# A change to a kernel

A Trainium2 kernel in Tile for eight cores. Each change is traced through the code before it is run; then its result is given, and at the end why.

## The inputs

From the reference program:

~~~python
kernel_name = 'mk_adj_resnorm_d4_adj_512_f62af0'
~~~

The reference program's inputs, by name, type and shape, before any split over the cores:

~~~text
x: bfloat16 [128, 64, 512]
adj: bfloat16 [128, 64, 64]
L0_gnn_Wv: bfloat16 [512, 512]
L0_gnn_bv: bfloat16 [512]
L0_gnn_aw: bfloat16 [1024, 1]
L0_gnn_ab: bfloat16 [1]
L0_gnn_Wk: bfloat16 [3, 512, 512]
L0_gnn_bk: bfloat16 [3, 512]
L1_gnn_W1: bfloat16 [512, 512]
L1_gnn_b1: bfloat16 [512]
L1_gnn_W2: bfloat16 [512, 512]
L1_gnn_b2: bfloat16 [512]
L1_gnn_W3: bfloat16 [512, 512]
L1_gnn_b3: bfloat16 [512]
L2_gnn_Wq_w: bfloat16 [512, 512]
L2_gnn_Wq_b: bfloat16 [512]
L2_gnn_Wk_w: bfloat16 [512, 512]
L2_gnn_Wk_b: bfloat16 [512]
L2_gnn_Wv_w: bfloat16 [512, 512]
L2_gnn_Wv_b: bfloat16 [512]
L3_gnn_W_qk: bfloat16 [128, 512]
L3_gnn_W_v: bfloat16 [512, 512]
~~~

## The kernel

This version passes the check below.

~~~python
from concourse import mybir
F32 = mybir.dt.float32
BF = mybir.dt.bfloat16
AF = mybir.ActivationFunctionType
OP = mybir.AluOpType
AX = mybir.AxisListType
ALL = ("core_a", "core_b", "hbm")
N_T = 8
G_T = 2
N_G = N_T // G_T
W_G = G_T * 128
def input_shard_spec():
    return {
        "x": (ALL, None, None),
        "adj": (ALL, None, None),
        "L2_gnn_Wq_w": (None, ("core_a", "core_b")),
        "L2_gnn_Wk_w": (None, "hbm"),
    }
def kernel(tc, ins, outs):
    nc = tc.nc
    out = outs[0]
    groups8 = [list(range(8))]
    V, S, P, T, SP = nc.vector, nc.scalar, nc.gpsimd, nc.tensor, nc.sync
    with (
        tc.sbuf_pool(name="wts", bufs=1) as wp,
        tc.sbuf_pool(name="act", bufs=2) as ap2,
        tc.sbuf_pool(name="tiles", bufs=4) as tp,
        tc.sbuf_pool(name="small", bufs=4) as sp,
        tc.psum_pool(name="big", bufs=6) as pb,
        tc.psum_pool(name="tiny", bufs=2) as pt,
    ):
        xrows = ins["x"].rearrange("g n d -> (g n) d")
        xT = [None] * N_G
        x_sb = [wp.tile([128, G_T, 512], BF, name=f"x_sb{g}") for g in range(N_G)]
        wk = [wp.tile([128, 4, 512], BF, name=f"wk{k}") for k in range(3)]
        early = wp.tile([128, 4096], BF, name="early", tag="sh0")
        wvT = early[:, 0:2048].rearrange("p (c o) -> p c o", c=4)
        wk_s = early[:, 2048:3072].rearrange("p (c o) -> p c o", c=4)
        wq_s = early[:, 3072:3584].rearrange("p (c o) -> p c o", c=4)
        w1 = wp.tile([128, 4, 512], BF, name="w1")
        w2 = wp.tile([128, 4, 512], BF, name="w2")
        w3 = wp.tile([128, 4, 512], BF, name="w3")
        wv2T = wp.tile([128, 4, 512], BF, name="wv2T")
        wqkT = wp.tile([128, 4, 128], BF, name="wqkT")
        wv3T = wp.tile([128, 4, 512], BF, name="wv3T")
        rows = wp.tile([12, 128], BF, name="rows")
        rows2 = wp.tile([12, 128], BF, name="rows2")
        a_c = wp.tile([128, N_T, 64], BF, name="a_c")
        early2 = wp.tile([128, 4096], BF, name="early2", tag="sh1")
        bk_b = early2[:, 0:1536].rearrange("p (k o) -> p k o", k=3)
        a_bd = early2[:, 1536:2560].rearrange("p (t n) -> p t n", t=N_T)
        bvrep = early2[:, 2560:3072].rearrange("p (c n) -> p c n", c=4)
        b3_b = wp.tile([128, 512], BF, name="b3_b")
        bv2_b = wp.tile([128, 512], BF, name="bv2_b")
        ab_b = wp.tile([128, 1], BF, name="ab_b")
        def wview(name):
            return ins[name].rearrange("(c p) o -> p c o", p=128)
        def wkview(k):
            return ins["L0_gnn_Wk"][k].rearrange("(c p) o -> p c o", p=128)
        def load_x(g):
            SP.dma_start(out=x_sb[g][:], in_=xrows[g * W_G : g * W_G + W_G, :].rearrange("(t p) d -> p t d", p=128))
        S.dma_start(out=rows[0:8, :], in_=ins["L0_gnn_aw"].rearrange("(s f) o -> s (f o)", f=128))
        load_x(0)
        S.dma_start(out=wk[2][:], in_=wkview(2))
        P.dma_start(out=rows[8:12, :], in_=ins["L0_gnn_bv"].rearrange("(s f) -> s f", f=128))
        load_x(1)
        SP.dma_start_transpose(out=wvT, in_=ins["L0_gnn_Wv"][:, :])
        P.dma_start(out=ab_b[:], in_=ins["L0_gnn_ab"][:].partition_broadcast(128))
        S.dma_start(out=a_c[:], in_=ins["adj"].rearrange("(t g) i j -> (g i) t j", g=2))
        load_x(2)
        load_x(3)
        for i, n in enumerate(["L1_gnn_b1", "L1_gnn_b2", "L2_gnn_Wq_b"]):
            P.dma_start(out=rows2[4 * i : 4 * i + 4, :], in_=ins[n].rearrange("(s f) -> s f", f=128))
        S.dma_start(out=wk[1][:], in_=wkview(1))
        SP.dma_start(out=wk[0][:], in_=wkview(0))
        SP.dma_start(out=bk_b, in_=ins["L0_gnn_bk"][:, :].partition_broadcast(128))
        SP.dma_start(out=w1[:], in_=wview("L1_gnn_W1"))
        SP.dma_start(out=b3_b[:], in_=ins["L1_gnn_b3"][:].partition_broadcast(128))
        SP.dma_start(out=w2[:], in_=wview("L1_gnn_W2"))
        SP.dma_start_transpose(out=wv2T[:], in_=ins["L2_gnn_Wv_w"][:, :])
        SP.dma_start_transpose(out=wqkT[:], in_=ins["L3_gnn_W_qk"][:, :])
        SP.dma_start_transpose(out=wv3T[:], in_=ins["L3_gnn_W_v"][:, :])
        SP.dma_start(out=wq_s, in_=wview("L2_gnn_Wq_w"))
        SP.dma_start(out=wk_s, in_=wview("L2_gnn_Wk_w"))
        SP.dma_start(out=w3[:], in_=wview("L1_gnn_W3"))
        SP.dma_start(out=bv2_b[:], in_=ins["L2_gnn_Wv_b"][:].partition_broadcast(128))
        ident = wp.tile([128, 128], BF, name="ident")
        identf = wp.tile([128, 128], F32, name="identf")
        ones = wp.tile([128, 128], BF, name="ones")
        mhalf = wp.tile([128, G_T], F32, name="mhalf")
        V.memset(ones[:], 1.0)
        P.affine_select(out=ident[:], in_=ones[:], pattern=[[-1, 128]], compare_op=OP.is_equal, fill=0.0, base=0, channel_multiplier=1)
        V.memset(mhalf[:], -0.5)
        V.tensor_copy(out=identf[:], in_=ident[:])
        t_bd = [wp.tile([128, 2 * G_T, 128], BF, name=f"t_bd{b}") for b in range(N_G // 2)]
        wt_bd = [wp.tile([128, G_T, 128], BF, name=f"wt_bd{g}") for g in range(N_G)]
        V.memset(a_bd, 0.0)
        for b in range(N_G // 2):
            V.memset(t_bd[b][:], 0.0)
        for g in range(N_G):
            V.memset(wt_bd[g][:], 0.0)
        cols = wp.tile([128, 12], BF, name="cols")
        colsf = wp.tile([128, 4], F32, name="colsf")
        cols2 = wp.tile([128, 12], BF, name="cols2")
        cols2f = wp.tile([128, 12], F32, name="cols2f")
        wva = wp.tile([128, 4, 2], BF, name="wva")
        cst = wp.tile([128, 1], F32, name="cst")
        def columns2():
            ps = pt.tile([128, 12], BF, name="tiny")
            T.transpose(ps[:], rows2[:], ident[0:12, 0:12])
            V.tensor_copy(out=cols2[:], in_=ps[:])
            V.tensor_copy(out=cols2f[:], in_=ps[:])
        def attention_vectors():
            ps = pt.tile([128, 12], BF, name="tiny")
            T.transpose(ps[:], rows[:], ident[0:12, 0:12])
            V.tensor_copy(out=cols[:], in_=ps[:])
            V.tensor_copy(out=colsf[:], in_=ps[:, 8:12])
            aw2 = cols[:, 0:8].rearrange("p (s c) -> p c s", s=2)
            for c in range(4):
                V.tensor_scalar(out=bvrep[:, c, :], in0=ones[:], scalar1=colsf[:, c : c + 1], scalar2=None, op0=OP.mult)
            wva_ps = pt.tile([128, 5, 2], F32, name="tiny")
            for ic in range(4):
                for c in range(4):
                    T.matmul(wva_ps[:, ic, :], lhsT=wvT[:, c, ic * 128 : ic * 128 + 128], rhs=aw2[:, c, :], start=c == 0, stop=c == 3)
            for c in range(4):
                T.matmul(wva_ps[:, 4, :], lhsT=bvrep[:, c, :], rhs=aw2[:, c, :], start=c == 0, stop=c == 3)
            V.tensor_copy(out=wva[:], in_=wva_ps[:, 0:4, :])
            V.tensor_reduce(out=cst[:], in_=wva_ps[:, 4, :], axis=AX.X, op=OP.add)
            V.tensor_tensor(out=cst[:], in0=cst[:], in1=ab_b[:], op=OP.add)
        for h in range(2):
            q = slice(64 * h, 64 * h + 64)
            P.tensor_copy(out=a_bd[q, :, q], in_=a_c[q, :, :])
        at_bd = wp.tile([128, N_T, 128], BF, name="at_bd")
        def adj_t():
            at_ps = pb.tile([128, N_T, 128], BF, name="big")
            for t in range(N_T):
                T.transpose(at_ps[:, t, :], a_bd[:, t, :], ident[:])
            V.tensor_copy(out=at_bd[:], in_=at_ps[:])
        bsum = wp.tile([128, 512], F32, name="bsum")
        P.tensor_tensor(out=bsum[:], in0=bk_b[:, 0, :], in1=bk_b[:, 1, :], op=OP.add)
        P.tensor_tensor(out=bsum[:], in0=bsum[:], in1=bk_b[:, 2, :], op=OP.add)
        def proj(ps, xt, k, w, first=True, last=True):
            for c in range(4):
                T.matmul(ps[:], lhsT=xt[:, c, k * 128 : k * 128 + 128], rhs=w[:, c, :], start=first and c == 0, stop=last and c == 3)
        def bank():
            return pb.tile([128, 512], F32, name="big")
        def keep(ps, name):
            t = tp.tile([128, 512], BF, name=name, tag="mid", bufs=10)
            S.copy(t[:], ps[:])
            return t
        def layernorm(rs, name):
            mv = sp.tile([128, G_T, 2], F32, name="mv")
            for k, r in enumerate(rs):
                st = sp.tile([128, 6], F32, name="st")
                V.bn_stats(out=st[:], in_=r[:])
                V.bn_aggr(out=mv[:, k, :], in_=st[:])
            rstd = sp.tile([128, G_T], F32, name="rstd")
            P.tensor_scalar(out=rstd[:], in0=mv[:, :, 1], scalar1=1e-5, scalar2=None, op0=OP.add)
            nb = sp.tile([128, 1], F32, name="nb")
            P.tensor_scalar(out=nb[:], in0=mv[:, 0, 0:1], scalar1=-1.0, scalar2=None, op0=OP.mult)
            P.tensor_tensor(out=rstd[:], in0=rstd[:], in1=mhalf[:], op=OP.pow)
            P.tensor_tensor(out=nb[:], in0=nb[:], in1=rstd[:, 0:1], op=OP.mult)
            ys = [tp.tile([128, 512], BF, name=name, tag="xr", bufs=16) for _ in rs]
            S.activation(ys[0][:], rs[0][:], AF.Identity, bias=nb[:], scale=rstd[:, 0:1])
            V.tensor_scalar(out=ys[1][:], in0=rs[1][:], scalar1=mv[:, 1, 0:1], scalar2=rstd[:, 1:2], op0=OP.subtract, op1=OP.mult)
            return ys
        def rtile():
            return tp.tile([128, 512], F32, name="r", bufs=6)
        def transposed(xs, name, eng, tag="fT", bufs=8):
            dst = ap2.tile([128, 4, W_G], BF, name=name, tag=tag, bufs=bufs)
            for k, x in enumerate(xs):
                ps = pt.tile([128, 4, 128], BF, name="tiny")
                for c in range(4):
                    T.transpose(ps[:, c, :], x[:, c * 128 : c * 128 + 128], ident[:])
                if eng is S:
                    S.copy(dst[:, :, k * 128 : k * 128 + 128], ps[:])
                else:
                    V.tensor_copy(out=dst[:, :, k * 128 : k * 128 + 128], in_=ps[:])
            return dst
        T_B = 2 * G_T
        tb = {}
        def transition_scores(b):
            s_ps = pt.tile([128, T_B, 2], F32, name="tiny")
            for k in range(T_B):
                for c in range(4):
                    T.matmul(s_ps[:, k, :], lhsT=xT[2 * b + k // G_T][:, c, k % G_T * 128 : k % G_T * 128 + 128], rhs=wva[:, c, :], start=c == 0, stop=c == 3)
            s_sb = sp.tile([128, T_B, 2], F32, name="s_sb", bufs=2)
            V.tensor_copy(out=s_sb[:], in_=s_ps[:])
            dj = sp.tile([128, T_B, 128], BF, name="dj", bufs=1)
            for k in range(T_B):
                if k % 2:
                    S.mul(dj[:, k, :], ident[:], s_sb[:, k, 0:1])
                else:
                    V.tensor_scalar(out=dj[:, k, :], in0=ident[:], scalar1=s_sb[:, k, 0:1], scalar2=None, op0=OP.mult)
            si = sp.tile([128, T_B], F32, name="si", bufs=2)
            V.tensor_scalar(out=si[:], in0=s_sb[:, :, 1], scalar1=cst[:], scalar2=None, op0=OP.add)
            tb[b] = dj, si
        def transition_softmax(b):
            dj, si = tb[b]
            e_ps = pb.tile([128, T_B, 128], F32, name="big")
            T.matmul(e_ps[:], lhsT=ones[:], rhs=dj[:], start=True, stop=True)
            e = sp.tile([128, T_B, 64], F32, name="eb", bufs=1)
            for h in range(2):
                q = slice(64 * h, 64 * h + 64)
                V.tensor_tensor(out=e[q, :, :], in0=e_ps[q, :, q], in1=si[q, :].unsqueeze(2).to_broadcast([64, T_B, 64]), op=OP.add)
            V.scalar_tensor_tensor(out=e[:], in0=e[:], scalar=0.2, in1=e[:], op0=OP.mult, op1=OP.max)
            S.activation(e[:], e[:], AF.Exp)
            V.tensor_tensor(out=e[:], in0=e[:], in1=a_c[:, b * T_B : b * T_B + T_B, :], op=OP.mult)
            rsum = sp.tile([128, T_B], F32, name="rsum", bufs=2)
            V.tensor_reduce(out=rsum[:], in_=e[:], axis=AX.X, op=OP.add)
            V.tensor_scalar(out=rsum[:], in0=rsum[:], scalar1=1e-12, scalar2=None, op0=OP.add)
            V.reciprocal(out=rsum[:], in_=rsum[:])
            for h in range(2):
                q = slice(64 * h, 64 * h + 64)
                V.tensor_tensor(out=t_bd[b][q, :, q], in0=e[q, :, :], in1=rsum[q, :].unsqueeze(2).to_broadcast([64, T_B, 64]), op=OP.mult)
        def transition_t(b):
            tt_ps = pt.tile([128, T_B, 128], BF, name="tiny")
            for k in range(T_B):
                T.transpose(tt_ps[:, k, :], t_bd[b][:, k, :], ident[:])
            tt = ap2.tile([128, T_B, 128], BF, name="tt", bufs=2)
            S.copy(tt[:], tt_ps[:])
            for g in range(2):
                tt_bd[2 * b + g] = tt[:, g * G_T : g * G_T + G_T, :]
        tt_bd = [None] * N_G
        KS = range(G_T)
        def l0_t(g):
            xT[g] = transposed([x_sb[g][:, k, :] for k in KS], "xT", V if g % 2 else S, "xT", N_G)
        u2, u1, x1 = {}, {}, {}
        def l0_u2(g, k):
            ps = bank()
            proj(ps, xT[g], k, wk[2])
            u2[g, k] = keep(ps, "u2")
        def l0_u1(g, k):
            ps = bank()
            proj(ps, xT[g], k, wk[1], last=False)
            T.matmul(ps[:], lhsT=tt_bd[g][:, k, :], rhs=u2[g, k][:], start=False, stop=True)
            u1[g, k] = keep(ps, "u1")
        def l0_h(g):
            rs = []
            for k in KS:
                ps = bank()
                proj(ps, xT[g], k, wk[0], last=False)
                T.matmul(ps[:], lhsT=tt_bd[g][:, k, :], rhs=u1[g, k][:], start=False, stop=True)
                h = rtile()
                V.tensor_tensor(out=h[:], in0=ps[:], in1=bsum[:], op=OP.add)
                V.scalar_tensor_tensor(out=h[:], in0=h[:], scalar=0.0, in1=x_sb[g][:, k, :], op0=OP.max, op1=OP.add)
                rs.append(h)
            x1[g] = layernorm(rs, "x1")
        zT, y1T, y2T, s2, s3, xb, x2 = ({} for _ in range(7))
        def feat(name):
            return ap2.tile([128, 4, W_G], BF, name=name, tag="fT", bufs=8)
        def biased(xs, row):
            res = []
            for x in xs:
                b = tp.tile([128, 512], F32, name="xb", bufs=6)
                P.tensor_tensor(out=b[:], in0=x[:], in1=row[:], op=OP.add)
                res.append(b)
            return res
        def l1_z(g):
            zT[g] = feat("zT")
            for k in KS:
                ps = pb.tile([128, 4, 128], F32, name="big")
                for c in range(4):
                    T.matmul(ps[:, c, :], lhsT=x1[g][k][:, c * 128 : c * 128 + 128], rhs=at_bd[:, g * G_T + k, :], start=True, stop=True)
                S.copy(zT[g][:, :, k * 128 : k * 128 + 128], ps[:])
            xb[g] = biased(x1[g], b3_b)
        def l1_y1(g):
            y1T[g] = feat("y1T")
            for o2 in range(2):
                ps = pb.tile([128, 2, W_G], F32, name="big")
                for o in range(2):
                    oc = 2 * o2 + o
                    for c in range(4):
                        T.matmul(ps[:, o, :], lhsT=w1[:, c, oc * 128 : oc * 128 + 128], rhs=zT[g][:, c, :], start=c == 0, stop=c == 3)
                for o in range(2):
                    oc = 2 * o2 + o
                    S.activation(y1T[g][:, oc, :], ps[:, o, :], AF.Relu, bias=cols2f[:, oc : oc + 1])
        def l1_s2(g, k):
            ps = bank()
            proj(ps, y1T[g], k, w2)
            s2[g, k] = keep(ps, "s2")
        def l1_y2(g):
            y2T[g] = feat("y2T")
            for o2 in range(2):
                ps = pb.tile([128, 2, W_G], F32, name="big")
                for o in range(2):
                    oc = 2 * o2 + o
                    for k in KS:
                        T.matmul(ps[:, o, k * 128 : k * 128 + 128], lhsT=s2[g, k][:, oc * 128 : oc * 128 + 128], rhs=at_bd[:, g * G_T + k, :], start=True, stop=True)
                for o in range(2):
                    oc = 2 * o2 + o
                    V.tensor_scalar(out=y2T[g][:, oc, :], in0=ps[:, o, :], scalar1=cols2f[:, 4 + oc : 5 + oc], scalar2=0.0, op0=OP.add, op1=OP.max)
        def l1_s3(g, k):
            ps = bank()
            proj(ps, y2T[g], k, w3)
            s3[g, k] = keep(ps, "s3")
        def l1_out(g):
            rs = []
            for k in KS:
                ps = bank()
                T.matmul(ps[:], lhsT=at_bd[:, g * G_T + k, :], rhs=s3[g, k][:], start=True, stop=True)
                r = rtile()
                V.tensor_tensor(out=r[:], in0=ps[:], in1=xb[g][k][:], op=OP.add)
                rs.append(r)
            x2[g] = layernorm(rs, "x2")
        x2T, pT, x3T, v2, x3, pr, v3 = ({} for _ in range(7))
        def l2_t(g):
            x2T[g] = transposed(x2[g], "x2T", V)
            xb[g] = biased(x2[g], bv2_b)
        ex = {}
        def l2_p(g):
            m_all, cvec = ex["m"]
            pT[g] = feat("pT")
            for o2 in range(2):
                ps = pb.tile([128, 2, W_G], F32, name="big")
                for o in range(2):
                    oc = 2 * o2 + o
                    for c in range(4):
                        T.matmul(ps[:, o, :], lhsT=m_all[:, 2 * c + oc // 2, (oc % 2) * 128 : (oc % 2) * 128 + 128], rhs=x2T[g][:, c, :], start=c == 0, stop=c == 3)
                for o in range(2):
                    oc = 2 * o2 + o
                    S.activation(pT[g][:, oc, :], ps[:, o, :], AF.Identity, bias=cvec[:, oc : oc + 1])
        def l2_s(g):
            ps = pb.tile([128, G_T, 128], F32, name="big")
            for k in KS:
                for c in range(4):
                    T.matmul(ps[:, k, :], lhsT=x2T[g][:, c, k * 128 : k * 128 + 128], rhs=pT[g][:, c, k * 128 : k * 128 + 128], start=c == 0, stop=c == 3)
            e = sp.tile([128, G_T, 64], F32, name="e", bufs=2)
            for h in range(2):
                q = slice(64 * h, 64 * h + 64)
                S.activation(e[q, :, :], ps[q, :, q], AF.Exp)
                V.tensor_tensor(out=wt_bd[g][q, :, q], in0=e[q, :, :], in1=at_bd[q, g * G_T : g * G_T + G_T, q], op=OP.mult)
        def l2_v(g, k):
            ps = bank()
            proj(ps, x2T[g], k, wv2T)
            v2[g, k] = keep(ps, "v2")
        def l2_o(g):
            den = pt.tile([128, G_T], F32, name="tiny")
            for k in KS:
                T.matmul(den[:, k : k + 1], lhsT=wt_bd[g][:, k, :], rhs=ones[:, 0:1], start=True, stop=True)
            rden = sp.tile([128, G_T], F32, name="rden")
            V.reciprocal(out=rden[:], in_=den[:])
            rs = []
            for k in KS:
                ps = bank()
                T.matmul(ps[:], lhsT=wt_bd[g][:, k, :], rhs=v2[g, k][:], start=True, stop=True)
                r = rtile()
                V.scalar_tensor_tensor(out=r[:], in0=ps[:], scalar=rden[:, k : k + 1], in1=xb[g][k][:], op0=OP.mult, op1=OP.add)
                rs.append(r)
            x3[g] = layernorm(rs, "x3")
        def l3_t(g):
            x3T[g] = transposed(x3[g], "x3T", S)
        l3 = {}
        def l3_qk(g):
            qk = pb.tile([128, G_T, 128], F32, name="big")
            for k in KS:
                for c in range(4):
                    T.matmul(qk[:, k, :], lhsT=x3T[g][:, c, k * 128 : k * 128 + 128], rhs=wqkT[:, c, :], start=c == 0, stop=c == 3)
            kk = sp.tile([128, G_T, 64], BF, name="kk", bufs=2)
            qq = sp.tile([128, G_T, 64], F32, name="qq", bufs=2)
            V.tensor_copy(out=kk[:], in_=qk[:, :, 64:128])
            S.mul(qq[:], qk[:, :, 0:64], 0.125)
            l3[g] = qq, kk
        def l3_ak(g):
            qq, kk = l3[g]
            ak = pt.tile([128, G_T, 64], F32, name="tiny")
            for k in KS:
                T.matmul(ak[:, k, :], lhsT=at_bd[:, g * G_T + k, :], rhs=kk[:, k, :], start=True, stop=True)
            V.tensor_tensor(out=qq[:], in0=qq[:], in1=ak[:], op=OP.mult)
            w = sp.tile([128, G_T], F32, name="w")
            V.tensor_reduce(out=w[:], in_=qq[:], axis=AX.X, op=OP.add)
            l3[g] = w
        def l3_sm(g):
            wT = pt.tile([G_T, 128], F32, name="tiny")
            T.transpose(wT[:], l3[g][:], identf[:])
            mx = sp.tile([G_T, 2], F32, name="mx")
            wv = wT[:].rearrange("k (g n) -> k g n", g=2)
            V.tensor_reduce(out=mx[:], in_=wv, axis=AX.X, op=OP.max)
            ew = sp.tile([G_T, 2, 64], F32, name="ew")
            V.tensor_tensor(out=ew[:], in0=wv, in1=mx[:].unsqueeze(2).to_broadcast([G_T, 2, 64]), op=OP.subtract)
            S.activation(ew[:], ew[:], AF.Exp)
            sm = sp.tile([G_T, 2], F32, name="sm")
            V.tensor_reduce(out=sm[:], in_=ew[:], axis=AX.X, op=OP.add)
            V.reciprocal(out=sm[:], in_=sm[:])
            V.tensor_tensor(out=ew[:], in0=ew[:], in1=sm[:].unsqueeze(2).to_broadcast([G_T, 2, 64]), op=OP.mult)
            l3[g] = ew
        def l3_p(g):
            p_ps = pt.tile([128, G_T], F32, name="tiny")
            T.transpose(p_ps[:], l3[g][:].rearrange("k g n -> k (g n)"), identf[0:G_T, 0:G_T])
            pr[g] = sp.tile([128, G_T], F32, name="pr")
            V.tensor_copy(out=pr[g][:], in_=p_ps[:])
        every = []
        orows = out.rearrange("(r t g) n d -> t (g n) r d", r=8, t=N_T)
        def l3_v(g, k):
            v3[g, k] = bank()
            proj(v3[g, k], x3T[g], k, wv3T)
        def l3_o(g):
            rs = []
            for k in KS:
                r = rtile()
                V.scalar_tensor_tensor(out=r[:], in0=v3[g, k][:], scalar=pr[g][:, k : k + 1], in1=x3[g][k][:], op0=OP.mult, op1=OP.add)
                rs.append(r)
            for k, o in enumerate(layernorm(rs, "o")):
                t = g * G_T + k
                cc = ex["cc"]
                inc = cc.remote_dma_broadcast_einops(every[t][:], o[:], remote_sem=cc.sems[t], repeat="R p f -> S p R f")
                cc.wait_inc(cc.sems[t], inc, acquire=[every[t][:]])
                SP.dma_start(out=orows[t], in_=every[t][:])
        def exchange_m():
            m_mine = wp.tile([128, 260], BF, name="m_mine")
            m_all = wp.tile([128, 8, 260], BF, name="m_all")
            for i, w in enumerate((wvT, wv2T, wqkT, wv3T)):
                P.tensor_copy(out=m_all[:, i, 0:1], in_=w[:, 3, 127:128])
            m_ps = pb.tile([128, 256], F32, name="big")
            for c in range(4):
                T.matmul(m_ps[:], lhsT=wq_s[:, c, :], rhs=wk_s[:, c, :], start=c == 0, stop=c == 3)
            S.copy(m_mine[:, 0:256], m_ps[:])
            c_ps = pt.tile([128, 2], F32, name="tiny")
            for h in range(2):
                for c in range(4):
                    T.matmul(c_ps[:, h : h + 1], lhsT=wk_s[:, c, h * 128 : h * 128 + 128], rhs=cols2[:, 8 + c : 9 + c], start=c == 0, stop=c == 3)
            V.tensor_copy(out=m_mine[:, 256:258], in_=c_ps[:])
            V.tensor_tensor(out=m_mine[:, 258:260], in0=c_ps[:], in1=m_mine[:, 256:258], op=OP.subtract)
            with tc.collective(replica_groups=groups8, shared_outs=[m_all[:]], sems=1) as cc:
                inc = cc.remote_dma_broadcast_einops(m_all[:], m_mine[:], remote_sem=cc.sems[0], repeat="R p f -> S p R f")
                cc.wait_inc(cc.sems[0], inc, acquire=[m_all[:]])
            cvec = wp.tile([128, 2, 2], F32, name="cvec")
            P.tensor_tensor(out=cvec[:], in0=m_all[:, 0:2, 256:258], in1=m_all[:, 0:2, 258:260], op=OP.add)
            ex["m"] = m_all, cvec[:].rearrange("p a b -> p (a b)")
        pair = lambda f: lambda g: [f(g, k) for k in KS]
        u2_, u1_, s2_, s3_, v_, v3_ = map(pair, (l0_u2, l0_u1, l1_s2, l1_s3, l2_v, l3_v))
        order = [
            (l0_t, 0), (u2_, 0), (l0_t, 1), (attention_vectors,), (transition_scores, 0), (u2_, 1), (transition_softmax, 0),
            (l0_t, 2), (u2_, 2), (l0_t, 3), (transition_scores, 1), (transition_t, 0), (u1_, 0), (transition_softmax, 1), (u2_, 3), (l0_h, 0),
            (u1_, 1), (transition_t, 1), (l0_h, 1), (u1_, 2), (adj_t,), (columns2,), (u1_, 3),
            (l1_z, 0), (l1_y1, 0), (l0_h, 2), (l1_z, 1), (s2_, 0), (l1_y1, 1), (l0_h, 3), (exchange_m,),
            (l1_y2, 0), (l1_z, 2), (s2_, 1), (s3_, 0), (l1_y1, 2), (l1_y2, 1), (l1_out, 0), (l1_z, 3),
            (s2_, 2), (s3_, 1), (l2_t, 0), (l2_p, 0), (l1_y2, 2), (l1_out, 1), (l1_y1, 3), (v_, 0),
            (l2_s, 0), (s3_, 2), (l2_t, 1), (l2_o, 0), (s2_, 3), (l2_p, 1), (l1_out, 2), (l1_y2, 3),
            (v_, 1), (l2_s, 1), (l3_t, 0), (s3_, 3), (l3_qk, 0), (l2_o, 1), (l2_t, 2), (l3_ak, 0), (l2_p, 2), (l3_sm, 0), (v3_, 0), (l3_p, 0), (l3_o, 0),
            (l1_out, 3), (v_, 2), (l2_s, 2), (l3_t, 1), (l3_qk, 1), (l2_o, 2), (l2_t, 3), (l3_ak, 1), (l2_p, 3), (l3_sm, 1), (v3_, 1), (l3_p, 1), (l3_o, 1),
            (v_, 3), (l2_s, 3), (l3_t, 2), (l3_qk, 2), (l2_o, 3), (l3_ak, 2), (v3_, 2), (l3_sm, 2), (l3_p, 2), (l3_o, 2),
            (l3_t, 3), (l3_qk, 3), (l3_ak, 3), (v3_, 3), (l3_sm, 3), (l3_p, 3), (l3_o, 3),
        ]
        split = next(i for i, e in enumerate(order) if e[0] is l3_t)
        with tc.manual_schedule(engines={mybir.EngineType.PE}):
            for fn, *args in order[:split]:
                fn(*args)
        every += [wp.tile([128, 8, 512], BF, name=f"every{t}", tag=f"sh{t}" if t < 2 else f"every{t}") for t in range(N_T)]
        with tc.collective(replica_groups=groups8, shared_outs=[e[:] for e in every], sems=N_T) as cc:
            ex["cc"] = cc
            with tc.manual_schedule(engines={mybir.EngineType.PE}):
                for fn, *args in order[split:]:
                    fn(*args)
~~~

## The check

Each version is built for the chip and then run in the instruction-level simulator with its race detector on. The run must end, and the outputs must be finite and agree with the reference within bounds. A version can fail by a data race, a semaphore race, a deadlock, NaN or inf, wrong values, a read of memory that it has not written, or a refusal by the build. The simulator fills memory that was never written with NaN and refuses most reads of bytes that still belong to an earlier tile. Tile gives a tile its slot at its first write; tiles of one tag take their slots in the order in which the code first writes them, while other ready work may be reordered; a deadlock over slots is found when the kernel is built.

## Change 1, to the kernel above

~~~diff
--- before.py
+++ after.py
@@ -1,4 +1,5 @@
 from concourse import mybir
+from concourse.libnrt import PhysicalAddress, get_dma_mask_from_physical, logical_to_physical_core_id
 F32 = mybir.dt.float32
 BF = mybir.dt.bfloat16
 AF = mybir.ActivationFunctionType
@@ -16,6 +17,12 @@
         "L2_gnn_Wq_w": (None, ("core_a", "core_b")),
         "L2_gnn_Wk_w": (None, "hbm"),
     }
+def to_rank0(arm):
+    first = arm.logical - arm.logical % 8
+    phys = [logical_to_physical_core_id(first + r, arm.node_id_4, trn_type="TRN2") for r in range(8)]
+    masks = [get_dma_mask_from_physical(p, phys[0]) for p in phys]
+    assert phys[arm.logical % 8] == arm.pa.phys
+    return arm.logical % 8, PhysicalAddress.from_phys(phys[0]), masks
 def kernel(tc, ins, outs):
     nc = tc.nc
     out = outs[0]
@@ -33,7 +40,7 @@
         xT = [None] * N_G
         x_sb = [wp.tile([128, G_T, 512], BF, name=f"x_sb{g}") for g in range(N_G)]
         wk = [wp.tile([128, 4, 512], BF, name=f"wk{k}") for k in range(3)]
-        early = wp.tile([128, 4096], BF, name="early", tag="sh0")
+        early = wp.tile([128, 3584], BF, name="early", tag="sh0")
         wvT = early[:, 0:2048].rearrange("p (c o) -> p c o", c=4)
         wk_s = early[:, 2048:3072].rearrange("p (c o) -> p c o", c=4)
         wq_s = early[:, 3072:3584].rearrange("p (c o) -> p c o", c=4)
@@ -46,7 +53,7 @@
         rows = wp.tile([12, 128], BF, name="rows")
         rows2 = wp.tile([12, 128], BF, name="rows2")
         a_c = wp.tile([128, N_T, 64], BF, name="a_c")
-        early2 = wp.tile([128, 4096], BF, name="early2", tag="sh1")
+        early2 = wp.tile([128, 3584], BF, name="early2", tag="sh1")
         bk_b = early2[:, 0:1536].rearrange("p (k o) -> p k o", k=3)
         a_bd = early2[:, 1536:2560].rearrange("p (t n) -> p t n", t=N_T)
         bvrep = early2[:, 2560:3072].rearrange("p (c n) -> p c n", c=4)
@@ -400,12 +407,22 @@
                 r = rtile()
                 V.scalar_tensor_tensor(out=r[:], in0=v3[g, k][:], scalar=pr[g][:, k : k + 1], in1=x3[g][k][:], op0=OP.mult, op1=OP.add)
                 rs.append(r)
-            for k, o in enumerate(layernorm(rs, "o")):
+            os = layernorm(rs, "o")
+            cc = ex["cc"]
+            for arm in tc.SwitchCoreId([mybir.EngineType.Pool], n=256):
+                r, dst, masks = to_rank0(arm)
+                if r == 0:
+                    cc.wait_entry_barrier(synchronizes=[every[g * G_T + k][:] for k in KS])
+                for k, o in enumerate(os):
+                    t = g * G_T + k
+                    if r:
+                        cc.remote_dma(every[t][:, r - 1, :], o[:], remote_sem=cc.sems[t], pid=dst.pnc, routing_id=dst.rid, dma_engine_mask=masks[r])
+                    else:
+                        cc.wait_inc(cc.sems[t], sum(m.bit_count() for m in masks[1:]), acquire=[every[t][:]])
+            for k, o in enumerate(os):
                 t = g * G_T + k
-                cc = ex["cc"]
-                inc = cc.remote_dma_broadcast_einops(every[t][:], o[:], remote_sem=cc.sems[t], repeat="R p f -> S p R f")
-                cc.wait_inc(cc.sems[t], inc, acquire=[every[t][:]])
-                SP.dma_start(out=orows[t], in_=every[t][:])
+                SP.dma_start(out=orows[t][:, 0, :], in_=o[:])
+                SP.dma_start(out=orows[t][:, 1:8, :], in_=every[t][:])
         def exchange_m():
             m_mine = wp.tile([128, 260], BF, name="m_mine")
             m_all = wp.tile([128, 8, 260], BF, name="m_all")
@@ -446,7 +463,7 @@
         with tc.manual_schedule(engines={mybir.EngineType.PE}):
             for fn, *args in order[:split]:
                 fn(*args)
-        every += [wp.tile([128, 8, 512], BF, name=f"every{t}", tag=f"sh{t}" if t < 2 else f"every{t}") for t in range(N_T)]
+        every += [wp.tile([128, 7, 512], BF, name=f"every{t}", tag=f"sh{t}" if t < 2 else f"every{t}") for t in range(N_T)]
         with tc.collective(replica_groups=groups8, shared_outs=[e[:] for e in every], sems=N_T) as cc:
             ex["cc"] = cc
             with tc.manual_schedule(engines={mybir.EngineType.PE}):
~~~

### Trace

1. The hunks in order.
 - The import adds `PhysicalAddress`, `get_dma_mask_from_physical` and `logical_to_physical_core_id`.
 - `to_rank0(arm)` returns the rank in the group of eight, the address of rank 0 and eight DMA masks.
 - `early` (tag `sh0`) goes from 4096 to 3584 columns.
 - `early2` (tag `sh1`) does the same.
 - `l3_o` loses the broadcast, the wait on every core and the full store. It gains a Pool switch over core ids: ranks 1 to 7 send `o` to rank 0, and rank 0 waits. Two SP stores per `t` then follow outside the switch.
 - `every[t]` goes from `[128, 8, 512]` to `[128, 7, 512]`.

2. Do the views of `early` still fit? `wvT` takes 0 to 2048, `wk_s` 2048 to 3072 and `wq_s` 3072 to 3584, so the last one ends exactly at the new width. In `early2`, `bk_b` ends at 1536, `a_bd` at 2560 and `bvrep` at 3072. The new `every` row is 7 * 512 = 3584 elements, 7168 bytes, equal to the shrunken partners under `sh0` and `sh1`. Space falls by 1 KiB per partition for each of the eight slots. No overflow arises here.

3. Are the store shapes right? `orows` is `t (g n) r d`, so `orows[t]` is `[128, 8, 512]`. `orows[t][:, 0, :]` is `[128, 512]`, as `o` is. `orows[t][:, 1:8, :]` is `[128, 7, 512]`, as `every[t]` is. The two DRAM ranges are disjoint for each `t`, so the two stores have no write conflict. Both sides of each store are BF16 in SBUF against the same output as before, so the dtype treatment does not change.

4. The send, by hand. On g=0, k=0, t=0, rank 1 writes `every[0][:, 0, :]` on rank 0, rank 4 writes `every[0][:, 3, :]`, and rank 7 writes `every[0][:, 6, :]`. Index `r - 1` runs 0 to 6 within seven rows. On g=3, k=1, t=7, the same holds with `cc.sems[7]`. Row `r - 1` of `every[t]` is stored at output row block `r`, since the slice starts at 1. On rank 0 the result therefore has its own `o` at r=0 and peer r at position r, which is the order that the broadcast form stored.

5. Semaphore arithmetic. Rank 0 waits for `sum(m.bit_count() for m in masks[1:])`, seven masks, one per sender, and each sender passes `masks[r]` from the same function. Can the wait be met early by other increments? In this collective `cc.sems[t]` belongs to one `t`, and only the seven senders increment it on rank 0, so the sum needs all of them. The Trainium skill's DMA page says each participating engine's last descriptor posts its own strongly ordered increment after its data, so a count per engine is consistent with a full total. How `remote_dma` turns a mask into increments is in lines not printed.

6. May a sender write rank 0's `every[0]` while rank 0 still reads `early` in slot `sh0`? Last readers of `early` lie in `attention_vectors` and `exchange_m`, both before the split. Rank 0 calls `cc.wait_entry_barrier(synchronizes=...)` for tiles 2g and 2g+1. Whether `remote_dma` holds the sender on that barrier is not printed. Rank 0 sends nothing, so the explicit call on its arm is plausibly the matching half. No fault can be shown from the printed lines, and no order can be claimed either.

7. Do the arms and the code after them stay ordered? The SP stores read `os` and `every[t]`. `os` is written by ScalarE and VectorE in `layernorm`; Tile generates the waits from those accesses. Tile also orders the `every[t]` store after the acquire in rank 0's arm. The remote sends and the SP stores both only read `o`, so there is no hazard between them. Tag `xr` has 16 buffers; `o` is its last use for each g, and later reuse waits on these readers.

8. Who writes `every[t]` before the SP read on ranks 1 to 7? The stores stand outside the switch:
 `SP.dma_start(out=orows[t][:, 1:8, :], in_=every[t][:])`
 They run on every core. Before the change each core received a broadcast from all eight and did `cc.wait_inc(..., acquire=[every[t][:]])`. Now every send names `pid=dst.pnc` with `dst` built from `phys[0]`, so the bytes land on rank 0 only. On rank 3, for instance, the Pool arm issues two sends per g and never acquires anything. No other line writes `every`.

9. What does rank 3 read then? For t=0 and t=1 the slots are `sh0` and `sh1`, whose bytes still hold `early` and `early2`: `wvT`, `wk_s`, `wq_s`, `bk_b` and the rest. For t=2 to t=7 the tags `every2` to `every7` are fresh slots that no instruction on that core ever wrote. The simulator fills such memory with NaN and refuses bytes of an earlier tile. The build can still succeed, because rank 0's arm supplies a write of the tile in the traced program; the defect appears when the other cores run.

10. Is that read harmless if only rank 0's output counts? The row order on rank 3 also puts its own `o` at block 0, so its `out` could not match a full reference anyway. The shape of the edit suggests that its author expected only rank 0's output to matter. The check still fails a read of memory that the version has not written, and it says so for the run, not for one core. Nothing printed restricts the simulated cores or the compared outputs to rank 0, though nothing rules that out.

11. The remaining places. `to_rank0` uses `arm.logical - arm.logical % 8`, so each of the 256 arms finds its own group. The assertion ties `phys[arm.logical % 8]` to `arm.pa.phys`; whether it holds for all 256 arms depends on unseen functions. The `m_all` exchange in `exchange_m` is untouched, and no crossbar transpose is added; its `P.tensor_copy` reads of the transposed weights still precede the remote traffic.

12. Weighing. Rank 0's path traces cleanly: shapes, row order and counts agree. Ranks 1 to 7 certainly store seven rows that were never received. The first such store is t=0, over stale `early` bytes, followed by NaN memory from t=2. A refused read comes before any NaN in an output or comparison of values. The main chance of a pass is that the outputs and reads of ranks 1 to 7 are not judged. The forecast is a read of unwritten or stale memory.

Verdict before the run: it reads memory that it has not written, or goes out of bounds (chance of passing: 36 in 100).

### Result

The version read memory that it had not written, or went out of bounds.

~~~text
concourse.bass_interp.WorkerFailure: Worker process crashed during simulation: 6 (exit code 1), 7 (exit code 1), 8 (exit code 1)
Worker 6 raised RuntimeError: Attempt to read data for sbuf tensor every0_1236 (id: 201) accessed memory that's potentially conflicting with
- early_119 (line 43, id: 13)
(The other workers' errors are in this exception's `raised`, and on stderr.)
~~~

## Trying a fix

Steps 8 and 9 found this fault. The message's `every0_1236` is `every[0]`, and `early_119`, created at line 43, is the earlier tile under tag `sh0`. A repair must confine the seven-row store to the core that receives those rows, for all eight values of `t`.

~~~diff
--- before.py
+++ after.py
@@ -420,8 +420,8 @@
                     else:
                         cc.wait_inc(cc.sems[t], sum(m.bit_count() for m in masks[1:]), acquire=[every[t][:]])
+                        P.dma_start(out=orows[t][:, 1:8, :], in_=every[t][:])
             for k, o in enumerate(os):
                 t = g * G_T + k
                 SP.dma_start(out=orows[t][:, 0, :], in_=o[:])
-                SP.dma_start(out=orows[t][:, 1:8, :], in_=every[t][:])
         def exchange_m():
             m_mine = wp.tile([128, 260], BF, name="m_mine")
~~~

Only rank 0 now reads `every[t]`, inside the arm that acquires it, and the switch already covers Pool. Waiting there cannot block a sender, since rank 0 sends nothing. Slot sizes and counts stay as they were. The remaining risks are that blocks 1 to 7 of the other ranks' outputs stay unwritten, which fails if they are judged, and that the mask counts or the entry barrier hide a second fault. A pass is somewhat more likely than not. Chance of passing: 66 in 100.

The patched version passed the check.

The run confirms that rank 0's copy of the seven-row store is the only one needed to pass; the patched version was not run on a chip. The patch cures the fault. On rank 0 the wait for the peers' rows now sits on Pool instead of SP, so later Pool work there can be held behind it. "A repair must confine" is too strong: writing `every` on ranks 1 to 7 first would also avoid the read of stale bytes.

## Why change 1 failed

The deciding rule is that the simulator refuses most reads of bytes that still belong to an earlier tile, this store's read among them. It comes from the check as stated and from the message. Before the change the broadcast filled all eight rows on every core, and the wait on each core guarded its own store.

On a chip the same store would copy leftover SBUF bytes into seven of eight row blocks of `out` on ranks 1 to 7. No such run is shown; harm counts only if those outputs are used, and the patched version leaves those blocks unstored.

The trace in hindsight. The forecast was right, by the right cause. Steps 8 and 9 decided it, and both hold on that point. Step 1's "rank 0 waits" is loose: `cc.wait_inc` only declares the count, and it is the later store of `every[t]` on rank 0 that waits for it.

The result settles part of step 10's doubt: cores other than rank 0 are simulated and a refused read there fails the run. The pass of the patched version shows that the check does not need blocks 1 to 7 of `out` on ranks 1 to 7. It also keeps the shapes, row order and count of steps 3 to 5.

Steps 5, 6 and 11 rested on left-out lines: the mask's increments, the sender's barrier and the functions on which the printed assertion in `to_rank0` depends. The patched version leaves all of these as they were, and it passed.

To carry over. When a broadcast becomes a send to one rank, check every read of the receive buffer that stays outside the per-rank arm: on the other ranks nothing fills it, and a reused slot still holds the earlier tile.
